# A change to a kernel

A Trainium2 kernel in Tile for eight cores. Each change is traced through the code before it is run; then its result is given, and at the end why.

## The inputs

From the reference program:

~~~python
kernel_name = 'mk_macaron_d1_jaxref_r8_d4d0e9'
~~~

The reference program's inputs, by name, type and shape, before any split over the cores:

~~~text
L0_attn_hidden_states: bfloat16 [2, 1024, 128]
L0_attn_mu_x: bfloat16 [128]
L0_attn_W_x1: bfloat16 [160, 128]
L0_attn_W_x2: bfloat16 [128, 160]
L0_attn_x_bias: bfloat16 [5, 128]
L0_attn_W_r: bfloat16 [64, 128]
L0_attn_W_k: bfloat16 [64, 128]
L0_attn_W_v: bfloat16 [128, 128]
L0_attn_W_g: bfloat16 [128, 128]
L0_attn_A_w: bfloat16 [64, 128]
L0_attn_B_w: bfloat16 [64, 64]
L0_attn_b_w: bfloat16 [64]
L0_attn_bonus: bfloat16 [4, 16]
L0_attn_gn_weight: bfloat16 [128]
L0_attn_gn_bias: bfloat16 [128]
L0_attn_W_o: bfloat16 [128, 128]
L0_ffn_router_w: bfloat16 [8, 128]
L0_ffn_w1: bfloat16 [8, 512, 128]
L0_ffn_b1: bfloat16 [8, 512]
L0_ffn_w2: bfloat16 [8, 128, 512]
L0_ffn_b2: bfloat16 [8, 128]
~~~

## The kernel

This version passes the check below. Parts that the changes do not touch are left out, as marked.

~~~python
import numpy as np
import ml_dtypes
import concourse.bass as bass
from concourse import masks, mybir
BF = mybir.dt.bfloat16
F32 = mybir.dt.float32
ALU = mybir.AluOpType
ACTF = mybir.ActivationFunctionType
PSUM = bass.MemoryType.PSUM
AX = mybir.AxisListType.X
GROUPS = [list(range(8))]
EPS = 1e-5
ONE = 96
def input_shard_spec():
    every = ("core_a", "core_b", "hbm")
    return {
        "L0_attn_hidden_states": ("core_a", ("core_b", "hbm"), None),
        "L0_ffn_w1": (every, None, None),
        "L0_ffn_w2": (every, None, None),
        "L0_ffn_b1": (every, None),
    }
def _constants():
    bf = ml_dtypes.bfloat16
    eye = np.eye(128)
    head = np.arange(128) // 32
    same = (head[:, None] == head[None, :]).astype(np.float64)
    center = eye - same / 32.0
    mean32 = same / 32.0
    vh = np.arange(128) // 64
    hk = (np.arange(128) % 64) // 16
    sel = np.zeros((128, 144))
    sel[np.arange(128), hk * 32 + vh * 16 + 15] = 1.0
    col_h = np.arange(128) // 32
    col_vh = (np.arange(128) % 32) // 16
    bmask = ((hk[:, None] == col_h[None, :]) & (vh[:, None] == col_vh[None, :])).astype(np.float64)
    hsum = (hk[:, None] == col_h[None, :]).astype(np.float64)
    dup = np.zeros((128, 128))
    dup[np.arange(64), np.arange(64)] = 1.0
    dup[np.arange(64), 64 + np.arange(64)] = 1.0
    rest = np.concatenate([center, mean32, bmask, hsum, dup, sel], axis=1)
    prev = np.zeros((8, 8))
    mask = np.zeros((8, 8))
    for r in range(8):
        if r % 4:
            prev[r, r - 1] = 1.0
        for q in range(8):
            mask[r, q] = float(q // 4 == r // 4 and q < r)
    return rest.astype(bf), prev.astype(bf), mask.astype(np.float32)
def kernel(tc, ins, outs):
    nc = tc.nc
    pe, ve, ac, gp, sy = nc.tensor, nc.vector, nc.scalar, nc.gpsimd, nc.sync
    I = {k.replace("L0_", ""): v for k, v in ins.items()}
    rest_np, prev_np, mask_np = _constants()
    rest_d = nc.inline_tensor(rest_np, name="c_rest")
    prev_d = nc.inline_tensor(prev_np, name="c_prev")
    mask_d = nc.inline_tensor(mask_np, name="c_mask")
    pid = sy.partition_id()
    from contextlib import ExitStack
    es = ExitStack()
    with es:
        cp = es.enter_context(tc.tile_pool(name="const", bufs=1))
        wk = es.enter_context(tc.tile_pool(name="work", bufs=2))
        pp = es.enter_context(tc.tile_pool(name="psum", bufs=1, space=PSUM))
        def sb(shape, dt, name):
            return cp.tile(shape, dt, name=name)
        def ps(name, shape, dt, tag, bufs):
            return pp.tile(shape, dt, name=name, tag=tag, bufs=bufs)
        def psA(name, shape=(128, 512), dt=F32):
            return ps(name, list(shape), dt, "A", 3)
        def psB(name, shape=(128, 512), dt=F32):
            return ps(name, list(shape), dt, "B", 2)
        def psC(name, shape=(128, 512), dt=F32):
            return ps(name, list(shape), dt, "C", 2)
        def psD(name, shape=(128, 256), dt=F32):
            return ps(name, list(shape), dt, "D", 1)
        xin = I["attn_hidden_states"]
        x0 = sb([128, 2, 128], BF, "x0")
# ... lines 78 to 89 left out
        gp.memset(b2n[:], 0.0)
        sy.dma_start(out=w1n[:], in_=I["ffn_w1"][0].rearrange("(p q) c -> p q c", q=4))
        sy.dma_start(out=w2n[:], in_=I["ffn_w2"][0])
        sy.dma_start(out=b1c[:], in_=I["ffn_b1"][0:1, :].rearrange("o (p q) -> (o p) q", q=4))
        sy.dma_start(out=x0[:].rearrange("p j c -> p (j c)"), in_=xin[0, :, :].rearrange("(p j) c -> p (j c)", j=2))
        sy.dma_start(out=rw[:], in_=I["ffn_router_w"][:, :])
        ac.preload_act_table_set("natural_log_exp_and_others")
        rest = sb([128, 784], BF, "rest")
        center = rest[:, 0:128]
        mean32 = rest[:, 128:256]
        bmask = rest[:, 256:384]
        hsum = rest[:, 384:512]
        dup = rest[0:64, 512:640]
        def sel(j):
            return rest[:, 640 + 15 - j:640 + 15 - j + 128]
        wx1a = sb([128, 128], BF, "wx1a")
        wx1b = sb([32, 128], BF, "wx1b")
        wx2 = sb([128, 160], BF, "wx2")
        wr = sb([64, 128], BF, "wr")
        wkk = sb([64, 128], BF, "wkk")
        wv = sb([128, 128], BF, "wv")
        wg = sb([128, 128], BF, "wg")
        aw = sb([64, 128], BF, "aw")
        bw = sb([64, 64], BF, "bw")
        wo = sb([128, 128], BF, "wo")
        vrow = sb([8, 128], BF, "vrow")
        brow = sb([2, 64], BF, "brow")
        prevsel = sb([8, 1], BF, "prevsel")
        rmask = sb([128, 8], F32, "rmask")
        sy.dma_start(out=vrow[0:1, :], in_=I["attn_mu_x"][:].unsqueeze(0))
        sy.dma_start(out=rest[:], in_=rest_d[:, :])
        sy.dma_start(out=wv[:], in_=I["attn_W_v"][:, :])
        sy.dma_start(out=vrow[1:6, :], in_=I["attn_x_bias"][:, :])
        sy.dma_start(out=wr[:], in_=I["attn_W_r"][:, :])
        sy.dma_start(out=wkk[:], in_=I["attn_W_k"][:, :])
        sy.dma_start(out=wg[:], in_=I["attn_W_g"][:, :])
        sy.dma_start(out=aw[:], in_=I["attn_A_w"][:, :])
        sy.dma_start(out=bw[:], in_=I["attn_B_w"][:, :])
        sy.dma_start(out=b2n[0:8, :], in_=I["ffn_b2"][:, :])
        sy.dma_start(out=brow[0:1, :], in_=I["attn_b_w"][:].unsqueeze(0))
        sy.dma_start(out=brow[1:2, :], in_=I["attn_bonus"][:, :].rearrange("h k -> (h k)").unsqueeze(0))
        sy.dma_start(out=vrow[6:7, :], in_=I["attn_gn_weight"][:].unsqueeze(0))
        sy.dma_start(out=vrow[7:8, :], in_=I["attn_gn_bias"][:].unsqueeze(0))
        sy.dma_start(out=wo[:], in_=I["attn_W_o"][:, :])
        sy.dma_start(out=prevsel[:], in_=prev_d[bass.ds(pid, 1), :].rearrange("o r -> r o"))
        sy.dma_start(out=rmask[:], in_=mask_d[bass.ds(pid, 1), :].broadcast_to([128, 8]))
        epst = sb([128, 1], F32, "epst")
        ve.memset(epst[:], EPS)
        ones64 = sb([128, 64], F32, "ones64")
        suf = sb([128, 4, 64], F32, "suf")
        pre = sb([128, 4, 64], F32, "pre")
        sstf = sb([128, 1058], BF, "sst")
        sst = sstf[:, 0:1056].rearrange("p (j b) -> p j b", b=66)
        pb = sb([128, 65], F32, "pb")
        dp = sb([128, 16], F32, "dp")
        xna = sb([128, 2, 128], BF, "xna")
        xnc = sb([128, 2, 128], BF, "xnc")
        o128 = sb([128, 128], BF, "o128")
        epsrow = [sb([128, 130], BF, f"epsrow{q}") for q in range(2)]
        halo_all = sb([8, 128], F32, "halo_all")
        recv = sb([128, 8, 16], F32, "recv")
        recvd = sb([128, 8], F32, "recvd")
        def warm(n, cols=512):
            pw_ = psD("p_warm", (128, 512))
            for _ in range(n):
                pe.matmul(pw_[:, 0:cols], dmy[:, 0:128], dmy[:, 0:cols], start=True, stop=True)
        def warmb(n, cols=256):
            if n:
                pw_ = psB("p_warmb")
                for _ in range(n):
                    pe.matmul(pw_[:, 0:cols], dmy[:, 0:128], dmy[:, 0:cols], start=True, stop=True)
        def w1t(e, fc):
            return wall[:, fc, e, 0:128]
        def w2t(e, fc):
            return wall[:, fc, e, 128:256]
        ET = mybir.EngineType
        every = sb([128, 8, 256], BF, "every")
        cc = es.enter_context(tc.collective(
            replica_groups=GROUPS, sems=13, shared_outs=[wall[:], halo_all[:], recvd[:], recv[:], every[:]]))
        def spread(k, dst, src, repeat="R p f -> S p R f"):
            inc = cc.remote_dma_broadcast_einops(dst, src, remote_sem=cc.sems[k], repeat=repeat)
            cc.wait_inc(cc.sems[k], inc, acquire=[dst])
        with tc.manual_schedule(engines={ET.PE, ET.Activation, ET.DVE, ET.Pool}):
            class FFN:
                def __init__(self, src, srct, tagn, g1):
                    self.src, self.srct, self.t, self.g1 = src, srct, tagn, g1
                    self.ht = {}
                    self.xt = {}
                    self.pr = {}
                    self.xs = None
                    self.banks = {}
                def scale(self, xn):
                    self.xn = xn
                    for j in range(2):
                        ve.tensor_scalar(xn[:, j, :], self.src[:, j * 128:(j + 1) * 128], self.mv[:, j, 0:1],
                                         self.rs[:, j:j + 1], op0=ALU.subtract, op1=ALU.mult)
                    ve.memset(xn[:, :, ONE:ONE + 1], 1.0)
                def logits(self):
                    t = self.t
                    pl = psC("p_l" + t)
                    for j in range(2):
                        pe.matmul(pl[:, j * 8:(j + 1) * 8], self.srct[:, j * 128:(j + 1) * 128], rwt[:], start=True, stop=True)
                    self.lg = pl[:, 0:16].rearrange("p (j e) -> p j e", j=2)
                def top(self, between=None):
                    t, lg = self.t, self.lg
                    self.m8 = m8 = wk.tile([128, 2, 8], F32, name="m8" + t)
                    self.ex = ex = wk.tile([128, 2, 8], F32, name="ex" + t)
                    self.sel2 = sel2 = wk.tile([128, 2, 8], F32, name="sel2" + t)
                    self.selp = selp = wk.tile([128, 2, 8], F32, name="selp" + t)
                    for j in range(2):
                        ve.max(m8[:, j, :], lg[:, j, :])
                    ve.tensor_tensor(ex[:], lg, m8[:, :, 0:1].broadcast_to([128, 2, 8]), ALU.subtract)
                    if between:
                        between()
                def top2(self):
                    lg, m8, sel2, selp = self.lg, self.m8, self.sel2, self.selp
                    ve.tensor_tensor(sel2[:], lg, m8[:, :, 1:2].broadcast_to([128, 2, 8]), ALU.is_ge)
                    ve.tensor_scalar(selp[:], sel2[:], 1e-9, None, op0=ALU.max)
                def exps(self):
                    for j in range(2):
                        ac.activation(self.ex[:, j], self.ex[:, j], ACTF.Exp, scale=self.rs[:, j:j + 1])
                def gates(self, scaled=False):
                    t, ex = self.t, self.ex
                    exp_ = wk.tile([128, 2, 8], F32, name="exp" + t)
                    exs = wk.tile([128, 2, 8], F32, name="exs" + t)
                    dn = wk.tile([128, 2], F32, name="dn" + t)
                    ve.tensor_tensor(exp_[:], ex[:], self.selp[:], ALU.mult)
                    ve.tensor_tensor(exs[:], ex[:], self.sel2[:], ALU.mult)
                    ve.tensor_reduce(dn[:].unsqueeze(2), exp_[:], AX, ALU.add)
                    ve.reciprocal(dn[:], dn[:])
                    self.exs = exs
                    self.g2 = g2 = wk.tile([128, 2, 8, 2], BF, name="g2" + t)
                    dr = dn
                    if scaled:
                        dr = wk.tile([128, 2], F32, name="dr" + t)
                        ve.tensor_tensor(dr[:], dn[:], self.rs[:], ALU.mult)
                    self.dr = dr
                    ve.tensor_tensor(g2[:], exs[:].unsqueeze(3).broadcast_to([128, 2, 8, 2]),
                                     dr[:].unsqueeze(2).unsqueeze(3).broadcast_to([128, 2, 8, 2]), ALU.mult)
                    gp.tensor_tensor(self.g1[:, :, 0:8], exs[:], dn[:].unsqueeze(2).broadcast_to([128, 2, 8]), ALU.mult)
                def gatest(self):
                    pg = self.pt3[:, 4:6]
                    for j in range(2):
                        pe.transpose(pg[:, j], self.g1[:, j, :], eye)
                    self.gt = wk.tile([128, 2, 128], BF, name="gt" + self.t)
                    ac.copy(self.gt[:], pg)
                def plain(self):
                    pt = psB("p_xp" + self.t, (128, 2, 128), BF)
                    for j in range(2):
                        pe.transpose(pt[:, j, :], self.xn[:, j, :], eye)
                    self.pt = pt
                def plain_copy(self):
                    self.xp = wk.tile([128, 256], BF, name="xp" + self.t)
                    ve.tensor_copy(self.xp[:], self.pt[:].rearrange("c j t -> c (j t)"))
                def gated(self):
                    self.xg = wk.tile([128, 2, 2, 128], BF, name="xg" + self.t)
                    for j in range(2):
                        ve.tensor_tensor(
                            self.xg[:, :, j].rearrange("p e (a d) -> p e a d", d=2),
                            self.xn[:, j, :].rearrange("p (a d) -> p a d", d=2).unsqueeze(1).broadcast_to([128, 2, 64, 2]),
                            self.g2[:, j, 6:8].unsqueeze(2).broadcast_to([128, 2, 64, 2]), ALU.mult)
                def gated_t(self):
                    self.pt3 = psC("p_xg" + self.t, (128, 6, 128), BF)
                    for j in range(2):
                        for e in range(2):
                            pe.transpose(self.pt3[:, e * 2 + j], self.xg[:, e, j, :], eye)
                def gated_copy(self):
                    xt = wk.tile([128, 2, 256], BF, name="xgt" + self.t)
                    ve.tensor_copy(xt[:].rearrange("p e (j t) -> p (e j) t", j=2), self.pt3[:, 0:4])
                    for e in range(2):
                        self.xt[6 + e] = xt[:, e, :]
                def h_mm(self, step, bank, cols=slice(0, 256)):
                    kind, fc, m = step
                    for q in range(2):
                        e = 2 * m + q
                        x = self.xp if kind == "P" else self.xt[e]
                        pe.matmul(bank[q][:, q * 256 + cols.start:q * 256 + cols.stop], w1t(e, fc), x[:, cols], start=True,
                                  stop=True)
                def h_bank(self, on_dve, other=psA):
                    p = psA("p_h" + self.t)
                    return (p, other("p_hs" + self.t) if on_dve == 2 else p)
                def h(self, k, step, on_dve):
                    h = wk.tile([128, 512], BF, name="h" + self.t, bufs=6)
# ... lines 273 to 305 left out
                def h_by_tokens(self, k, step, js=(0, 1)):
                    h = wk.tile([128, 512], BF, name="h" + self.t, bufs=6)
                    kind, fc, m = step
                    for j, ps in zip(js, (psA("p_h" + self.t), psB("p_hs" + self.t))):
                        for q in range(2):
                            e = 2 * m + q
                            x = self.xp if kind == "P" else self.xt[e]
                            pe.matmul(ps[:, q * 128:(q + 1) * 128], w1t(e, fc), x[:, j * 128:(j + 1) * 128], start=True, stop=True)
                        ac.activation(h[:].rearrange("p (q j t) -> p j q t", q=2, j=2)[:, j],
                                      ps[:, 0:256].rearrange("p (q t) -> p q t", q=2), ACTF.Relu)
                    self.ht[k] = h
                def acc_mm(self, j, w, rhs, last=False):
                    start = j not in self.accs
                    if start:
                        self.accs[j] = self.new_accs[j]()
                    pe.matmul(self.accs[j][:, 0:128], w, rhs, start=start, stop=last)
                def y_half(self, k, step, j, last=False):
                    kind, fc, m = step
                    for q in range(2):
                        w = self.ht[k][:, q * 256 + j * 128:q * 256 + (j + 1) * 128]
                        self.acc_mm(j, w, w2t(2 * m + q, fc), last and q == 1)
                def gate_add(self, m, gf, js=(0, 1)):
                    g0 = 0 if gf.shape[2] == 2 else 2 * m
                    for q in range(2):
                        xs = wk.tile([128, 256], F32, name=f"xq{q}" + self.t)
                        for j in js:
                            c = slice(j * 128, j * 128 + 128)
                            ve.scalar_tensor_tensor(xs[:, c], self.ys[m][:, q * 256 + j * 128:q * 256 + (j + 1) * 128],
                                                    gf[:, j, g0 + q:g0 + q + 1], self.xs[:, c], ALU.mult, ALU.add)
                        self.xs = xs
# ... lines 336 to 356 left out
                def first(self, order, on_dve):
                    for k in range(2):
                        self.banks[k] = self.h_bank(on_dve[k], psB)
                    for j in range(2):
                        for k in range(2):
                            self.h_mm(order[k], self.banks[k], slice(j * 128, j * 128 + 128))
                def run(self, order, on_dve, lag, before, after, y_first=(), stop=None):
                    self.started = False
                    for k in range(stop or len(order) + lag):
# ... lines 366 to 376 left out
                def gate_plain(self, m):
                    self.pr[m] = pr = wk.tile([128, 2, 2, 128], BF, name="pr" + self.t)
                    for j in range(2):
                        ve.tensor_tensor(pr[:, j].rearrange("p e (a d) -> p e a d", d=2),
                                         self.ys[m][:].rearrange("p (e j a d) -> p j e a d", e=2, j=2, d=2)[:, j],
                                         self.g2[:, j, 2 * m:2 * m + 2].unsqueeze(2).broadcast_to([128, 2, 64, 2]), ALU.mult)
                def pair_sum(self, m, en):
                    self.s_ = wk.tile([128, 256], BF, name="prs" + self.t, bufs=3)
                    pr = self.pr.pop(m)
                    en.tensor_tensor(self.s_[:].rearrange("p (j c) -> p j c", j=2), pr[:, :, 0], pr[:, :, 1], ALU.add)
                def total(self, en, res=None):
                    if res is None and self.xs is None:
                        self.xs = self.s_
                        return
                    xs = wk.tile([128, 256], F32 if res is not None else BF, name="xs" + self.t)
                    en.tensor_tensor(xs[:], self.s_[:], (self.xs or res)[:], ALU.add)
                    self.xs = xs
                def bias2(self):
                    for j in range(2):
                        pe.matmul(self.acc[:, j * 128:(j + 1) * 128], self.gt[:, j, :], b2n[:], start=False, stop=False)
            vec = sb([128, 10], F32, "vec")
            mu_x, gw, gbias, b_w, bonus = vec[:, 0:1], vec[:, 6:7], vec[:, 7:8], vec[:, 8:9], vec[:, 9:10]
            mux = sb([128, 1], F32, "mux")
            omux = sb([128, 1], F32, "omux")
# ... lines 401 to 417 left out
            def prep_early(part):
                if part == 0:
                    p = pre_ps[0] = psD("p_mux", (128, 512))
                    pe.matmul(p[:, 0:1], vrow[0:1, :], eye[0:1, 0:1], start=True, stop=True)
                    pe.matmul(p[:, 128:256], wx1a[:], eye, start=True, stop=True)
                    pe.matmul(p[:, 256:288], wx1b[:], eye[0:32, 0:32], start=True, stop=True)
                    return
                p = pre_ps[1] = psC("p_wx2")
                pe.matmul(p[:, 256:384], wv[:], center, start=True, stop=True)
                pe.matmul(p[:, 0:128], wx2[:, 0:128], eye, start=True, stop=True)
                pe.matmul(p[0:32, 128:256], wx2[:, 128:160], eye, start=True, stop=True)
            def prep_early_copy(part):
                p = pre_ps[1 - part]
                if part == 0:
                    ac.copy(wvct[:], p[:, 256:384])
                    ac.copy(x2a[:], p[:, 0:128])
                    ac.copy(x2z[0:32, 4], p[0:32, 128:256])
                    for n in range(4):
                        r = slice(n * 32, n * 32 + 32)
                        gp.tensor_copy(x2z[r, n], x2a[r, :])
                    wv4 = wvct[:].rearrange("c (h u j) -> c u j h", h=4, u=2)
                    for u in range(2):
                        gp.tensor_copy(wvr[:, :, u], wv4[:, u].unsqueeze(3).broadcast_to([128, 16, 4, 16]))
                    return
                ac.copy(mux[:], p[:, 0:1])
                ac.activation(omux[:], p[:, 0:1], ACTF.Copy, scale=-1.0, bias=1.0)
                ac.mul(wx1mt[:, 0:160], p[:, 128:288], mux[:])
                ac.mul(wx1at[:, 0:160], p[:, 128:288], omux[:])
            def prep_mid():
                p = psA("p_w3")
                pe.matmul(p[:, 0:128], wr[:], dup, start=True, stop=True)
                pe.matmul(p[:, 128:256], wkk[:], dup, start=True, stop=True)
                pe.matmul(p[:, 256:384], wg[:], eye, start=True, stop=True)
                return p
            def prep_late():
                p = psD("p_w4", (128, 512))
                pe.matmul(p[:, 384:448], aw[:], eye[0:64, 0:64], start=True, stop=True)
                pe.matmul(p[:, 448:456], vrow[:], eye[0:8, 0:8], start=True, stop=True)
                for h2 in range(2):
                    pe.matmul(p[h2 * 64:(h2 + 1) * 64, 456:458], brow[:], eye[0:2, 0:2], start=True, stop=True)
                pe.matmul(p[0:64, 0:128], bw[:], dup, start=True, stop=True)
                pe.matmul(p[:, 128:384], wo[:], ec[:], start=True, stop=True)
                return p
            x0f = x0[:].rearrange("p j c -> p (j c)")
            x0t = sb([128, 256], F32, "x0t")
# ... lines 463 to 469 left out
            gp.dma_start(out=wx2[:], in_=I["attn_W_x2"][:, :])
            gp.memset(o128[:], 1.0 / 128)
            eps_hi = float(ml_dtypes.bfloat16(EPS))
            gp.memset(epsrow[0][:], eps_hi)
            gp.memset(epsrow[1][:], EPS - eps_hi)
            gp.memset(ones64[:], 1.0)
            for q in range(2):
                gp.memset(g1p[q][:], 0.0)
            gp.memset(suf[:, 3, :], 1.0)
            gp.memset(pre[:, 0, :], 1.0)
            gp.memset(sstf[:, 0:1], 0.0)
            gp.memset(pb[:, 0:1], 1.0)
            gp.memset(dp[:, 8:16], 1.0)
            warm(4)
            warm(3, 256)
            ve.tensor_scalar(ctr, eye, -1.0 / 128, None, op0=ALU.add)
            for q in (slice(0, 1), slice(1, 4)):
                n = q.stop - q.start
                ve.tensor_tensor(w1d[:, q], w1n[:, q], w1n[:, q, ONE:ONE + 1].broadcast_to([128, n, 128]), ALU.subtract)
                ve.tensor_copy(w1d[:, q, ONE:ONE + 1], b1c[:, q].unsqueeze(2))
            w2q = w2n[:].rearrange("c (p q) -> c q p", q=4)
            parts = (slice(0, 1), slice(1, 4))
            pwa = [psA("p_wa0", (128, 1, 128), BF), psA("p_wa1", (128, 3, 128), BF)]
            pwb = [psB("p_wb0", (128, 1, 128), BF), psB("p_wb1", (128, 3, 128), BF)]
            st1 = wk.tile([128, 2, 6], F32, name="sta")
            f1.mv = wk.tile([128, 2, 2], F32, name="mva")
            f1.rs = wk.tile([128, 2], F32, name="rsa")
            def wst_mm(part):
                for n, fc in enumerate(range(4)[parts[part]]):
                    pe.transpose(pwa[part][:, n, :], w1d[:, fc, :], eye)
                for n, fc in enumerate(range(4)[parts[part]]):
                    pe.transpose(pwb[part][:, n, :], w2q[:, fc], eye)
            wst_mm(0)
            ve.tensor_copy(wst[:, 0, 0, :], pwa[0][:, 0])
            ac.mul(wst[:, 0, 1, :], pwb[0][:, 0], 0.5)
            ptx = psC("p_x0t", (128, 256), BF)
            for j in range(2):
                pe.transpose(ptx[:, j * 128:(j + 1) * 128], x0[:, j, :], eye)
            ac.copy(x0t[:], ptx[:])
            prw = psC("p_rw", (128, 8), BF)
            pe.transpose(prw[:], rw[:], eye[0:8, 0:8])
            ac.copy(rwp[:], prw[:])
            for j in range(2):
                ve.bn_stats(st1[:, j, :], x0[:, j, :])
# ... lines 514 to 517 left out
            pe.matmul(prw[:, 0:8], ctr, rwp[:], start=True, stop=True)
            ac.copy(rwt[:], prw[:, 0:8])
            ac.activation(f1.rs[:], f1.mv[:, :, 1], ACTF.Ln, bias=epst[:])
            ac.activation(f1.rs[:], f1.rs[:], ACTF.Exp, scale=-0.5)
            ve.tensor_copy(wst[:, 1:4, 0, :], pwa[1][:])
            ve.tensor_scalar(wst[:, 1:4, 1, :], pwb[1][:], 0.5, None, op0=ALU.mult)
            for fc in range(4):
                spread(fc, wall[:, fc], wst[:, fc].rearrange("p a f -> p (a f)"))
# ... lines 526 to 546 left out
            order = ([("P", fc, m) for fc in range(2) for m in range(3)] + [("P", fc, m) for m in range(3) for fc in (2, 3)]
                     + [("G", fc, 3) for fc in range(4)])
            def zeros():
                gp.memset(cf[64:128], 0.0)
                gp.memset(d4z[:], 0.0)
            def half_b2():
                gp.tensor_scalar(b2n[:], b2n[:], 0.5, None, op0=ALU.mult)
            def gated1():
                f1.gated_t()
                f1.gated_copy()
            gf1 = sb([128, 2, 6], F32, "gf1")
            gp.tensor_tensor(gf1[:], f1.exs[:, :, 0:6], f1.dr[:].unsqueeze(2).broadcast_to([128, 2, 6]), ALU.mult)
            f1.xs = x0f
            relu1 = [0, 0, 0, 0, 1, 0, 1, 0, 1, 0, 0, 0, 0, 0, 0]
            f1.run(order, relu1, 2,
                   {2: [f1.gated], 5: [gated1], 8: [f1.gatest]},
                   {2: [lambda: prep_early_copy(0)], 6: [lambda: prep_early_copy(1), half_b2],
                    9: [lambda: f1.gate_add(0, gf1, (1, 0)), zeros], 11: [lambda: f1.gate_add(1, gf1, (1, 0))]},
                   (3,), stop=12)
            x1 = sb([128, 256], F32, "x1")
            x1c = sb([128, 2, 128], F32, "x1c")
            x1h = [sb([128, 2, 128], BF, f"x1h{q}") for q in range(2)]
            st = wk.tile([128, 2, 6], F32, name="stb")
            mv = wk.tile([128, 2, 2], F32, name="mvb")
            rs = wk.tile([128, 2], F32, name="rsb")
            def x1_half(j):
                q = slice(j * 128, (j + 1) * 128)
                ve.tensor_tensor(x1[:, q], f1.accs[j][:, 0:128], f1.xs[:, q], ALU.add)
                if j:
                    spread(4, halo_all[:], x1[127:128, 128:256], "R p f -> S (R p) f")
            f1.tail(order, relu1, gf1, (1, 0), x1_half)
            for j in (1, 0):
                ve.bn_stats(st[:, j, :], x1[:, j * 128:(j + 1) * 128])
            for j in (1, 0):
                ve.bn_aggr(mv[:, j, :], st[:, j, :])
            pw3 = prep_mid()
            pw4 = prep_late()
            ac.copy(w3t[:, 0:384], pw3[:, 0:384])
            ac.activation(rs[:], mv[:, :, 1], ACTF.Ln, bias=epst[:])
            ac.copy(vec[:], pw4[:, 448:458])
            ac.activation(rs[:], rs[:], ACTF.Exp, scale=-0.5)
            ac.copy(awt[:, 0:64], pw4[:, 384:448])
            ac.preload_act_table_set("exp_and_others")
            xa = sb([128, 2, 128], BF, "xa")
            warmb(9)
            hst = sb([8, 6], F32, "hst")
            hmv = sb([8, 2], F32, "hmv")
            hrs = sb([8, 1], F32, "hrs")
            hal = sb([128, 1], BF, "hal")
            ve.bn_stats(hst[:], halo_all[:])
            ve.bn_aggr(hmv[:], hst[:])
            hve = sb([8, 1], F32, "hve")
            ve.tensor_scalar(hve[:], hmv[:, 1:2], EPS, None, op0=ALU.add)
            gp.tensor_tensor(hrs[:], hve[:], mhalf[:], ALU.pow)
            gp.tensor_tensor(psr[0:8], prevsel[:], hrs[:], ALU.mult)
            ve.tensor_scalar(halc[0:8], halo_all[:], hmv[:, 0:1], None, op0=ALU.subtract)
            for j in (1, 0):
                ve.tensor_scalar(xa[:, j, :], x1[:, j * 128:(j + 1) * 128], mv[:, j, 0:1], rs[:, j:j + 1],
                                 op0=ALU.subtract, op1=ALU.mult)
            pt = [psC(f"p_xat{j}", (128, 128), BF) for j in range(2)]
            for j in (1, 0):
# ... lines 608 to 612 left out
            for j in range(2):
                gp.tensor_scalar(x1c[:, j], x1[:, j * 128:(j + 1) * 128], mv[:, j, 0:1], None, op0=ALU.subtract)
            gp.tensor_copy(x1h[0][:], x1c[:])
            gp.tensor_tensor(x1h[1][:], x1c[:], x1h[0][:], ALU.subtract)
            phl = psB("p_halo")
            pe.matmul(phl[:, 0:1], halc[:], psr[:], start=True, stop=True)
            dt_ = sb([128, 256], BF, "dt")
            ve.tensor_copy(hal[:], phl[:, 0:1])
            ve.tensor_copy(wo2[:], pw4[:, 128:384])
            ve.tensor_tensor(dt_[:, 64:256], xat[:, 0:192], xat[:, 64:256], ALU.subtract)
            ve.tensor_tensor(dt_[:, 1:64], xat[:, 192:255], xat[:, 1:64], ALU.subtract)
            ve.tensor_tensor(dt_[:, 0:1], hal[:], xat[:, 0:1], ALU.subtract)
            pz = psA("p_z0")
            pz1 = psA("p_z1")
# ... lines 627 to 637 left out
            def mu_mm(n, tile_):
                pms[n] = tile_
                pe.matmul(tile_[:, 0:256], x2z[:, n], (zt0 if n < 4 else zt1)[:], start=True, stop=True)
            def m_dve(n):
                ve.scalar_tensor_tensor(ms[n][:], pms[n][:, 0:256], vec[:, 1 + n:2 + n], dt_[:], ALU.add, ALU.mult)
            xv = sb([128, 256], BF, "xv")
            vct = sb([128, 256], BF, "vct")
# ... lines 645 to 654 left out
            def vr_mm(jj, tile_):
                pvr[jj] = tile_
                for q in range(2):
                    pe.matmul(tile_[:, q * 256:(q + 1) * 256], wvr[:, jj * 2 + q].rearrange("c u h k -> c (u h k)"), xv[:],
                              start=True, stop=True)
            def vr_ev(jj, copy):
                copy(vr[:, jj * 2:jj * 2 + 2, :], pvr[jj][:].rearrange("p (j t) -> p j t", j=2))
            d01 = pre[:, 2, :]
            d23 = suf[:, 1, :]
            d12 = sb([128, 64], F32, "d12")
            d4 = sb([128, 64], F32, "d4")
            k4 = sb([128, 4, 64], BF, "k4")
            q4 = sb([128, 4, 64], BF, "q4")
            qc = sb([128, 4, 64], BF, "qc")
            k4f = k4[:].rearrange("p i b -> p (i b)")
            cu = sb([64, 256], BF, "cu")
            cq = sb([64, 128], F32, "cq")
            cr = sb([64, 64], F32, "cr")
            qh, kh = qtf[0:64], ktf[0:64]
            qs = sb([128, 16, 4, 64], BF, "qs")
            pay = sb([128, 16], F32, "pay")
            coef = sb([128, 8], F32, "coef")
            e2 = sb([128, 14], F32, "e2")
            e4 = sb([128, 12], F32, "e4")
            def kv_mul(en, lo, n):
                en.tensor_tensor(kv[:, lo:lo + n, :], vr[:, lo:lo + n, :], k4f.unsqueeze(1).broadcast_to([128, n, 256]),
                                 ALU.mult)
            pkv = {}
            def kv_sum(g):
                pkv[g] = psB(f"p_kv{g}", (128, 4, 66))
                for i in range(4):
                    pe.matmul(pkv[g][:, :, 0:64], eye, kv[:, g * 4:g * 4 + 4, i * 64:(i + 1) * 64], start=i == 0, stop=False)
                pe.matmul(pkv[g][:, :, 64:66], dmy[:, 0:128], dmy[:, 0:8], start=False, stop=True)
            def scan(g):
                ve.tensor_tensor_scan(sstf[:, 1 + g * 264:265 + g * 264], d4z[:].rearrange("p j b -> p (j b)"),
                                      pkv[g][:].rearrange("p j b -> p (j b)"), 0.0, ALU.mult, ALU.add)
            def qs_mul(g, en):
                st_ = sst[:, g * 4:g * 4 + 4, 0:64]
                en.tensor_tensor(qs[:, g * 4:g * 4 + 4], q4[:].unsqueeze(1).broadcast_to([128, 4, 4, 64]),
                                 st_.unsqueeze(2).broadcast_to([128, 4, 4, 64]), ALU.mult)
            def qs_out(g, start=False):
                for j in range(g * 4, g * 4 + 4):
                    pe.matmul(oc[:], sel(j), qs[:, j].rearrange("p i b -> p (i b)"), start=start and j == g * 4, stop=False)
            HV = (slice(128, 256), slice(0, 128))
            pw = [psD("p_w1a", (128, 512)), psC("p_w1b")]
            for n, hv in enumerate(HV):
                pe.matmul(pw[n][:, 0:128], awt, xat[:, hv], start=True, stop=False)
            pw2 = [psC("p_w2a"), None]
            mu_mm(1, psB("p_mu1"))
            mu_mm(3, psA("p_mu3"))
# ... lines 705 to 707 left out
            for hv in HV:
                ve.scalar_tensor_tensor(ms[1][:, hv], pms[1][:, hv], vec[:, 2:3], dt_[:, hv], ALU.add, ALU.mult)
            m_dve(3)
            ve.tensor_tensor(xv[:], ms[3][:], xat[:], ALU.add)
            u2 = sb([128, 256], BF, "u2")
            ac.activation(u2[:], pms[2][:, 0:256], ACTF.Identity, bias=vec[:, 3:4])
# ... lines 714 to 740 left out
            for n in range(2):
                vr_ev(n, ac.copy)
            gp.tensor_tensor(d4[:], suf[:, 0, :], dec[:, 0, :], ALU.mult)
            gp.tensor_copy(d4z[:, :, 1:64], d4[:, 1:64].unsqueeze(1).broadcast_to([128, 4, 63]))
            gp.tensor_copy(pre[:, 1, :], dec[:, 0, :])
            gp.tensor_tensor(d01, dec[:, 0, :], dec[:, 1, :], ALU.mult)
            gp.tensor_tensor(pre[:, 3, :], d12[:], dec[:, 0, :], ALU.mult)
            pq = psC("p_q")
            pe.matmul(pq[:, 0:256], wrt, xat[:], start=True, stop=False)
            pe.matmul(pq[:, 0:256], wrt, ms[0][:], start=False, stop=True)
            vr_mm(4, psA("p_vr4"))
            vr_mm(5, psA("p_vr5"))
            ac.copy(qtf, pq[:, 0:256])
            for n in range(2, 6):
                vr_ev(n, ac.copy)
            kv_mul(ve, 0, 4)
            kv_sum(0)
            ve.tensor_copy(ktf, pk[:, 0:256])
            kv_mul(ve, 4, 4)
            gp.tensor_tensor(q4[:], qt[:], pre[:], ALU.mult)
            kv_mul(gp, 8, 2)
            vr_mm(6, psA("p_vr6"))
            vr_mm(7, psA("p_vr7"))
            vr_ev(6, ac.copy)
            vr_ev(7, ac.copy)
            ac.mul(cu[:], pq[0:64, 0:256], bonus[0:64])
            kv_sum(1)
            scan(0)
            ve.tensor_tensor_scan(pb[:, 1:65], d4[:], ones64[:], 1.0, ALU.mult, ALU.mult)
            gp.tensor_tensor(cf[0:64, 256:448], qh[:, 64:256], kh[:, 0:192], ALU.mult)
            spread(5, recvd[:].unsqueeze(2), pb[:, 64:65])
            gp.tensor_tensor(cf[0:64, 0:256], cu[:], kh, ALU.mult)
            kv_mul(ve, 10, 2)
            kv_sum(2)
            pv = psC("p_v")
            pe.matmul(pv[:, 0:256], wvct[:], xv[:], start=True, stop=True)
            ac.copy(vct[:], pv[:, 0:256])
            ac.preload_act_table_set("silu_and_others")
            pg = psC("p_gg")
            pe.matmul(pg[:, 0:256], wgt, xat[:], start=True, stop=False)
            pe.matmul(pg[:, 0:256], wgt, ms[4][:], start=False, stop=True)
            sl = sb([128, 256], BF, "sl")
            sgw = sb([128, 256], BF, "sgw")
            sgb = sb([128, 256], BF, "sgb")
            ac.activation(sl[:], pg[:, 0:256], ACTF.Silu)
            scan(1)
            kv_mul(ve, 12, 4)
            kv_sum(3)
            qs_mul(0, gp)
            scan(2)
            ve.scalar_tensor_tensor(dp[:, 0:8], recvd[:], 1.0, rmask[:], ALU.subtract, ALU.mult)
            qs_mul(1, ve)
            ve.tensor_scalar(dp[:, 0:8], dp[:, 0:8], 1.0, None, op0=ALU.add)
            scan(3)
            pc0 = psA("p_c0")
            pe.matmul(pc0[:, 0:448], hsum, cf[:, 0:448], start=True, stop=True)
            cb = sb([128, 640], BF, "cb")
            ac.copy(cb[:, 0:448], pc0[:, 0:448])
            ac.copy(pay[:], sst[:, :, 64])
            ac.preload_act_table_set("natural_log_exp_and_others")
            spread(6, recv[:], pay[:])
            gp.tensor_tensor(cq[:], qh[:, 128:256], kh[:, 0:128], ALU.mult)
            gp.tensor_tensor(cr[:], qh[:, 192:256], kh[:, 0:64], ALU.mult)
            gp.tensor_tensor(cf[0:64, 448:576], cq[:], decf[0:64, 64:192], ALU.mult)
            gp.tensor_tensor(cf[0:64, 576:640], cr[:], d12[0:64, :], ALU.mult)
            ve.tensor_tensor(e2[:], dp[:, 1:15], dp[:, 2:16], ALU.mult)
            px2t = [psA("p_x2t0"), None]
            px2 = psA("p_x2")
            def seed_x2t(j):
                for q in range(2):
                    pe.matmul(px2t[j][:, 0:128], x1h[q][:, j], eye, start=q == 0, stop=False)
            def seed_eps(p, n):
                for q in range(2):
                    pe.matmul(p[:, 0:n], o128[:], epsrow[q][:, 0:n], start=q == 0, stop=False)
            seed_x2t(0)
            pvar = [psC("p_var0"), None]
            seed_eps(pvar[0], 128)
            pvr2 = [psC("p_vr20"), None]
            seed_eps(pvr2[0], 129)
            oc = psD("p_oc")
            qs_out(1, True)
            px2t[1] = psB("p_x2t1")
            seed_x2t(1)
            qs_out(0)
            pvar[1] = psA("p_var1")
            seed_eps(pvar[1], 128)
            qs_mul(2, ve)
            ve.tensor_tensor(e4[:], e2[:, 0:12], e2[:, 2:14], ALU.mult)
            qs_out(2)
            qs_mul(3, ve)
            ve.tensor_tensor(coef[:], e4[:, 0:8], e4[:, 4:12], ALU.mult)
            pc1 = psB("p_c1")
            pe.matmul(pc1[:, 0:192], hsum, cf[:, 448:640], start=True, stop=True)
            ac.copy(cb[:, 448:640], pc1[:, 0:192])
            ac.activation(sgb[:].rearrange("p (j b i) -> p i j b", i=2, j=2), sl[:].rearrange("p (i j b) -> p i j b", i=2, j=2),
                          ACTF.Copy, scale=gbias)
            ac.mul(sgw[:], sl[:], gw)
            gp.tensor_tensor(qc[:], q4[:], pb[:, 0:64].unsqueeze(1).broadcast_to([128, 4, 64]), ALU.mult)
            qs_out(3)
            pvr2[1] = psB("p_vr21")
            cv = sb([128, 640], BF, "cv")
            ve.tensor_tensor(cv[:, 0:256], cb[:, 0:256], vct[:], ALU.mult)
            ve.tensor_tensor(coef[:], coef[:], rmask[:], ALU.mult)
            ve.tensor_tensor(cv[:, 256:448], cb[:, 256:448], vct[:, 0:192], ALU.mult)
            sc = sb([128, 16, 8], F32, "sc")
            ve.tensor_tensor(sc[:], recv[:].rearrange("p r j -> p j r"), coef[:].unsqueeze(1).broadcast_to([128, 16, 8]),
                             ALU.mult)
            si = sb([128, 16], F32, "si")
            ve.tensor_reduce(si[:].unsqueeze(2), sc[:], AX, ALU.add)
            ve.tensor_tensor(cv[:, 448:576], cb[:, 448:576], vct[:, 0:128], ALU.mult)
            sib = sb([128, 8, 16], BF, "sib")
            ve.tensor_tensor(sib[:], bmask.rearrange("p (a j) -> p a j", j=16), si[:].unsqueeze(1).broadcast_to([128, 8, 16]),
                             ALU.mult)
            gp.tensor_tensor(cv[:, 576:640], cb[:, 576:640], vct[:, 0:64], ALU.mult)
            pe.matmul(oc[:], eye, cv[:, 0:256], start=False, stop=False)
            pe.matmul(oc[:, 64:256], eye, cv[:, 256:448], start=False, stop=False)
            pe.matmul(oc[:, 128:256], eye, cv[:, 448:576], start=False, stop=False)
            pe.matmul(oc[:, 192:256], eye, cv[:, 576:640], start=False, stop=False)
            pe.matmul(oc[:], sib[:].rearrange("p a j -> p (a j)"), qc[:].rearrange("p i b -> p (i b)"), start=False, stop=True)
            sq = sb([128, 2, 128], BF, "sq")
            rg = sb([128, 2, 128], F32, "rg")
            ocg = sb([128, 256], F32, "ocg")
            yt = sb([128, 2, 128], BF, "yt")
            def halves(ap):
                return ap.rearrange("p (i j b) -> p j i b", i=2, j=2)
            for j in range(2):
                ac.activation(sq[:, j].rearrange("p (i b) -> p i b", i=2), halves(oc[:])[:, j], ACTF.Square)
# ... lines 868 to 893 left out
            rs2 = sb([128, 2], F32, "rs2")
            f2 = FFN(None, x2t, "c", g1p[1])
            f2.rs, f2.xn, f2.xp = rs2, xnc, xpc
            ONES = slice(ONE, ONE + 1)
            for j in range(2):
# ... lines 899 to 901 left out
                gp.tensor_copy(xpc[:, q], x2t[:, q])
            ve.tensor_tensor(xnc[:], px2v[:, 1], x1c[:], ALU.add)
            ve.tensor_tensor(x2[:].rearrange("p (j c) -> p j c", j=2), px2v[:, 0], x1[:].rearrange("p (j c) -> p j c", j=2),
                             ALU.add)
            for j in range(2):
                pe.matmul(pvr2[j][:, 0:128], o128[:], sq2[:, j], start=False, stop=False)
# ... lines 908 to 917 left out
            def token_std():
                ac.activation(rs2[:], lnt[:], ACTF.Exp, scale=-0.5)
                ac.activation(xnc[:, :, ONE], lnt[:], ACTF.Exp, scale=0.5)
                f2.exps()
                f2.gates(True)
                gp.tensor_tensor(gf[:], f2.exs[:, :, 4:6], f2.dr[:].unsqueeze(2).broadcast_to([128, 2, 2]), ALU.mult)
            f2.top()
            f2.ys = {}
# ... lines 926 to 928 left out
            def gated2():
                f2.gated_t()
                f2.gated_copy()
# ... lines 932 to 940 left out
            def out_half(j):
                ve.tensor_tensor(yo[:, tok[j]], f2.accs[j][:, 0:128], f2.xs[:, tok[j]], ALU.add)
            f2.tail(order, relu2, gf, (0, 1), out_half)
            rows = [slice(0, 32), slice(32, 80), slice(80, 128)]
# ... lines 945 to 950 left out
~~~

## The check

Each version is built for the chip and then run in the instruction-level simulator with its race detector on. The run must end, and the outputs must be finite and agree with the reference within bounds. A version can fail by a data race, a semaphore race, a deadlock, NaN or inf, wrong values, a read of memory that it has not written, or a refusal by the build. The simulator fills memory that was never written with NaN and refuses most reads of bytes that still belong to an earlier tile. Tile gives a tile its slot at its first write; tiles of one tag take their slots in the order in which the code first writes them, while other ready work may be reordered; a deadlock over slots is found when the kernel is built.

## Change 1, to the kernel above

~~~diff
--- before.py
+++ after.py
@@ -39,22 +39,21 @@
     dup[np.arange(64), 64 + np.arange(64)] = 1.0
     rest = np.concatenate([center, mean32, bmask, hsum, dup, sel], axis=1)
     prev = np.zeros((8, 8))
-    mask = np.zeros((8, 8))
+    follows = (np.arange(8) % 4 != 0).astype(np.float32)[:, None]
     for r in range(8):
         if r % 4:
             prev[r, r - 1] = 1.0
-        for q in range(8):
-            mask[r, q] = float(q // 4 == r // 4 and q < r)
-    return rest.astype(bf), prev.astype(bf), mask.astype(np.float32)
+    return rest.astype(bf), prev.astype(bf), follows
 def kernel(tc, ins, outs):
     nc = tc.nc
     pe, ve, ac, gp, sy = nc.tensor, nc.vector, nc.scalar, nc.gpsimd, nc.sync
     I = {k.replace("L0_", ""): v for k, v in ins.items()}
-    rest_np, prev_np, mask_np = _constants()
+    rest_np, prev_np, follows_np = _constants()
     rest_d = nc.inline_tensor(rest_np, name="c_rest")
     prev_d = nc.inline_tensor(prev_np, name="c_prev")
-    mask_d = nc.inline_tensor(mask_np, name="c_mask")
+    follows_d = nc.inline_tensor(follows_np, name="c_follows")
     pid = sy.partition_id()
+    pid_ve = ve.partition_id()
     from contextlib import ExitStack
     es = ExitStack()
     with es:
@@ -115,7 +114,7 @@
         vrow = sb([8, 128], BF, "vrow")
         brow = sb([2, 64], BF, "brow")
         prevsel = sb([8, 1], BF, "prevsel")
-        rmask = sb([128, 8], F32, "rmask")
+        follows = sb([128, 1], F32, "follows")
         sy.dma_start(out=vrow[0:1, :], in_=I["attn_mu_x"][:].unsqueeze(0))
         sy.dma_start(out=rest[:], in_=rest_d[:, :])
         sy.dma_start(out=wv[:], in_=I["attn_W_v"][:, :])
@@ -132,7 +131,7 @@
         sy.dma_start(out=vrow[7:8, :], in_=I["attn_gn_bias"][:].unsqueeze(0))
         sy.dma_start(out=wo[:], in_=I["attn_W_o"][:, :])
         sy.dma_start(out=prevsel[:], in_=prev_d[bass.ds(pid, 1), :].rearrange("o r -> r o"))
-        sy.dma_start(out=rmask[:], in_=mask_d[bass.ds(pid, 1), :].broadcast_to([128, 8]))
+        sy.dma_start(out=follows[:], in_=follows_d[bass.ds(pid, 1), :].broadcast_to([128, 1]))
         epst = sb([128, 1], F32, "epst")
         ve.memset(epst[:], EPS)
         ones64 = sb([128, 64], F32, "ones64")
@@ -141,7 +140,10 @@
         sstf = sb([128, 1058], BF, "sst")
         sst = sstf[:, 0:1056].rearrange("p (j b) -> p j b", b=66)
         pb = sb([128, 65], F32, "pb")
-        dp = sb([128, 16], F32, "dp")
+        dp = sb([128, 16, 8], F32, "dp")
+        hs = sb([128, 130], F32, "hs")
+        hr = sb([128, 16, 8], F32, "hr")
+        bmaskf = sb([128, 128], BF, "bmaskf")
         xna = sb([128, 2, 128], BF, "xna")
         xnc = sb([128, 2, 128], BF, "xnc")
         o128 = sb([128, 128], BF, "o128")
@@ -479,7 +481,8 @@
             gp.memset(pre[:, 0, :], 1.0)
             gp.memset(sstf[:, 0:1], 0.0)
             gp.memset(pb[:, 0:1], 1.0)
-            gp.memset(dp[:, 8:16], 1.0)
+            gp.memset(dp[:], 0.0)
+            gp.memset(hs[:, 0:1], 0.0)
             warm(4)
             warm(3, 256)
             ve.tensor_scalar(ctr, eye, -1.0 / 128, None, op0=ALU.add)
@@ -581,6 +584,7 @@
                 ve.bn_aggr(mv[:, j, :], st[:, j, :])
             pw3 = prep_mid()
             pw4 = prep_late()
+            ac.mul(bmaskf[:], bmask, follows[:])
             ac.copy(w3t[:, 0:384], pw3[:, 0:384])
             ac.activation(rs[:], mv[:, :, 1], ACTF.Ln, bias=epst[:])
             ac.copy(vec[:], pw4[:, 448:458])
@@ -668,14 +672,11 @@
             qc = sb([128, 4, 64], BF, "qc")
             k4f = k4[:].rearrange("p i b -> p (i b)")
             cu = sb([64, 256], BF, "cu")
-            cq = sb([64, 128], F32, "cq")
-            cr = sb([64, 64], F32, "cr")
+            cq = sb([64, 128], BF, "cq")
+            cr = sb([64, 64], BF, "cr")
             qh, kh = qtf[0:64], ktf[0:64]
             qs = sb([128, 16, 4, 64], BF, "qs")
             pay = sb([128, 16], F32, "pay")
-            coef = sb([128, 8], F32, "coef")
-            e2 = sb([128, 14], F32, "e2")
-            e4 = sb([128, 12], F32, "e4")
             def kv_mul(en, lo, n):
                 en.tensor_tensor(kv[:, lo:lo + n, :], vr[:, lo:lo + n, :], k4f.unsqueeze(1).broadcast_to([128, n, 256]),
                                  ALU.mult)
@@ -756,6 +757,7 @@
             kv_mul(ve, 0, 4)
             kv_sum(0)
             ve.tensor_copy(ktf, pk[:, 0:256])
+            ve.tensor_tensor_scan(pb[:, 1:65], d4[:], ones64[:], 1.0, ALU.mult, ALU.mult)
             kv_mul(ve, 4, 4)
             gp.tensor_tensor(q4[:], qt[:], pre[:], ALU.mult)
             kv_mul(gp, 8, 2)
@@ -763,17 +765,18 @@
             vr_mm(7, psA("p_vr7"))
             vr_ev(6, ac.copy)
             vr_ev(7, ac.copy)
-            ac.mul(cu[:], pq[0:64, 0:256], bonus[0:64])
             kv_sum(1)
             scan(0)
-            ve.tensor_tensor_scan(pb[:, 1:65], d4[:], ones64[:], 1.0, ALU.mult, ALU.mult)
             gp.tensor_tensor(cf[0:64, 256:448], qh[:, 64:256], kh[:, 0:192], ALU.mult)
             spread(5, recvd[:].unsqueeze(2), pb[:, 64:65])
+            kv_mul(ve, 10, 2)
+            ve.tensor_scalar(cu[:], qh, bonus[0:64], None, op0=ALU.mult)
             gp.tensor_tensor(cf[0:64, 0:256], cu[:], kh, ALU.mult)
-            kv_mul(ve, 10, 2)
             kv_sum(2)
             pv = psC("p_v")
             pe.matmul(pv[:, 0:256], wvct[:], xv[:], start=True, stop=True)
+            ac.copy(dp[:].rearrange("p j (g r) -> p j g r", g=2)[:, :, :, 1:4],
+                    recvd[:].rearrange("p (g r) -> p g r", g=2)[:, :, 1:4].unsqueeze(1).broadcast_to([128, 16, 2, 3]))
             ac.copy(vct[:], pv[:, 0:256])
             ac.preload_act_table_set("silu_and_others")
             pg = psC("p_gg")
@@ -788,10 +791,10 @@
             kv_sum(3)
             qs_mul(0, gp)
             scan(2)
-            ve.scalar_tensor_tensor(dp[:, 0:8], recvd[:], 1.0, rmask[:], ALU.subtract, ALU.mult)
             qs_mul(1, ve)
-            ve.tensor_scalar(dp[:, 0:8], dp[:, 0:8], 1.0, None, op0=ALU.add)
             scan(3)
+            ve.tensor_tensor(cq[:], qh[:, 128:256], kh[:, 0:128], ALU.mult)
+            ve.tensor_tensor(cr[:], qh[:, 192:256], kh[:, 0:64], ALU.mult)
             pc0 = psA("p_c0")
             pe.matmul(pc0[:, 0:448], hsum, cf[:, 0:448], start=True, stop=True)
             cb = sb([128, 640], BF, "cb")
@@ -799,11 +802,8 @@
             ac.copy(pay[:], sst[:, :, 64])
             ac.preload_act_table_set("natural_log_exp_and_others")
             spread(6, recv[:], pay[:])
-            gp.tensor_tensor(cq[:], qh[:, 128:256], kh[:, 0:128], ALU.mult)
-            gp.tensor_tensor(cr[:], qh[:, 192:256], kh[:, 0:64], ALU.mult)
             gp.tensor_tensor(cf[0:64, 448:576], cq[:], decf[0:64, 64:192], ALU.mult)
             gp.tensor_tensor(cf[0:64, 576:640], cr[:], d12[0:64, :], ALU.mult)
-            ve.tensor_tensor(e2[:], dp[:, 1:15], dp[:, 2:16], ALU.mult)
             px2t = [psA("p_x2t0"), None]
             px2 = psA("p_x2")
             def seed_x2t(j):
@@ -825,10 +825,8 @@
             pvar[1] = psA("p_var1")
             seed_eps(pvar[1], 128)
             qs_mul(2, ve)
-            ve.tensor_tensor(e4[:], e2[:, 0:12], e2[:, 2:14], ALU.mult)
             qs_out(2)
             qs_mul(3, ve)
-            ve.tensor_tensor(coef[:], e4[:, 0:8], e4[:, 4:12], ALU.mult)
             pc1 = psB("p_c1")
             pe.matmul(pc1[:, 0:192], hsum, cf[:, 448:640], start=True, stop=True)
             ac.copy(cb[:, 448:640], pc1[:, 0:192])
@@ -840,17 +838,14 @@
             pvr2[1] = psB("p_vr21")
             cv = sb([128, 640], BF, "cv")
             ve.tensor_tensor(cv[:, 0:256], cb[:, 0:256], vct[:], ALU.mult)
-            ve.tensor_tensor(coef[:], coef[:], rmask[:], ALU.mult)
             ve.tensor_tensor(cv[:, 256:448], cb[:, 256:448], vct[:, 0:192], ALU.mult)
-            sc = sb([128, 16, 8], F32, "sc")
-            ve.tensor_tensor(sc[:], recv[:].rearrange("p r j -> p j r"), coef[:].unsqueeze(1).broadcast_to([128, 16, 8]),
-                             ALU.mult)
-            si = sb([128, 16], F32, "si")
-            ve.tensor_reduce(si[:].unsqueeze(2), sc[:], AX, ALU.add)
+            ve.tensor_copy(hr[:], recv[:].rearrange("p r j -> p j r"))
             ve.tensor_tensor(cv[:, 448:576], cb[:, 448:576], vct[:, 0:128], ALU.mult)
+            ve.tensor_tensor_scan(hs[:, 1:129], dp[:].rearrange("p j r -> p (j r)"), hr[:].rearrange("p j r -> p (j r)"), 0.0,
+                                  ALU.mult, ALU.add)
             sib = sb([128, 8, 16], BF, "sib")
-            ve.tensor_tensor(sib[:], bmask.rearrange("p (a j) -> p a j", j=16), si[:].unsqueeze(1).broadcast_to([128, 8, 16]),
-                             ALU.mult)
+            ve.tensor_tensor(sib[:], bmaskf[:].rearrange("p (a j) -> p a j", j=16),
+                             hs[:, 0:128].rearrange("p (j r) -> p r j", r=8)[:, bass.ds(pid_ve, 1), :].broadcast_to([128, 8, 16]), ALU.mult)
             gp.tensor_tensor(cv[:, 576:640], cb[:, 576:640], vct[:, 0:64], ALU.mult)
             pe.matmul(oc[:], eye, cv[:, 0:256], start=False, stop=False)
             pe.matmul(oc[:, 64:256], eye, cv[:, 256:448], start=False, stop=False)
~~~

### Trace

1. The hunks, in order.
 - `_constants` returns `follows`, shape (8, 1) fp32, instead of the 8x8 `mask`.
 - `follows_d` replaces `mask_d`, and `pid_ve = ve.partition_id()` is new.
 - Tile `rmask` [128, 8] becomes `follows` [128, 1], with its DMA on sync.
 - `dp` grows to [128, 16, 8]. `hs` [128, 130], `hr` [128, 16, 8] and `bmaskf` [128, 128] are new.
 - The `dp` memset now covers the whole tile with 0.0, and `hs[:, 0:1]` is set to 0.
 - `ac.mul(bmaskf...)` is added after `prep_late`.
 - `cq` and `cr` become BF; `coef`, `e2` and `e4` go.
 - The `pb` scan moves up, before `kv_mul(ve, 4, 4)`.
 - `cu` moves from ACT reading `pq` to DVE reading `qh`, and `kv_mul(ve, 10, 2)` moves ahead of it.
 - `ac.copy` of `recvd` into `dp` is new.
 - The two `dp` operations on DVE go.
 - The `cq` and `cr` products move from Pool to DVE.
 - The `e2`, `e4`, `coef`, `sc` and `si` operations go.
 - `hr` copy, `hs` scan and a `sib` read at offset `pid_ve` replace them. No pool tag or semaphore index changes.

2. Is the new recurrence the old sum? Formerly `e2[i]=dp[i+1]*dp[i+2]`, `e4[i]` is the product of dp[i+1..i+4], and `coef[i]` of dp[i+1..i+8]. Here dp[q] was recvd[q] where the mask is 1, otherwise 1. So coef[q] for core r was the product of recvd over q < q' < r within the group, masked to q < r. The state was the sum of coef[q]*recv[q].
 Now the scan runs state = dp*state + hr over the flat index j*8 + r, the same op order that `scan(g)` uses (`ALU.mult, ALU.add`). The result for flat index n lands at hs[n+1].

3. Trips by hand, j = 0.
 - Index 0: dp is 0, so the state is recv[0], at hs[1].
 - Index 1: recvd[1]*recv[0] + recv[1], at hs[2].
 - Index 2: recvd[2]*(that) + recv[2], at hs[3].
 - Index 4: dp is 0, a restart with recv[4], at hs[5].
 Core 1 reads hs[1] = recv[0], old value coef[0] = 1 times recv[0]. Core 3 reads hs[3] = d2*d1*r0 + d2*r1 + r2, the old sum. Core 6 reads hs[6] = d5*r4 + r5, again the old sum.
 For the last j = 15, core 7 reads hs[127], which holds the result of flat index 126, group position 2. That matches as well.

4. What do cores 0 and 4 read? Core 0 reads hs[j*8]: hs[0] for j = 0, and the full state of the second group of j-1 otherwise. Core 4 reads the first group's final state. Neither may contribute. `follows` is 0 for r%4 == 0, so `bmaskf` is all zeros there and the finite value is multiplied away. A NaN at hs[0] would survive a zero product, but `gp.memset(hs[:, 0:1], 0.0)` closes that.

5. Which bytes of `dp` are live? `gp.memset(dp[:], 0.0)` fills all 128 columns. The ACT copy writes positions 1, 2, 3 of each group of four: destination [128, 16, 2, 3], strides 8, 4, 1. The source is `recvd` as [128, 2, 3] with a zero step over 16. The shapes agree, and partition plus three free dims fits the 4-D operand form. `Copy` needs no particular table: the Trainium skill's ScalarE page states copy is filler in every set.

6. Does the ACT copy of `recvd` hang or read too early? `spread(5, ...)` stands earlier in the code, with `cc.wait_inc(..., acquire=[dst])` naming `recvd`, and it is sent from `pb[:, 64:65]`. The copy therefore depends on arrivals from every core.
 Could a peer fail to send because its ACT is waiting? The send needs the `pb` scan (DVE), which needs `d4` (Pool) and the early memset of `ones64`. The Pool instruction before the spread needs `qh` (ACT, `ac.copy(qtf, ...)`) and `kh` (DVE). All of these precede the ACT copy in each engine's order. No peer's send lies behind its own `recvd` wait, so the wait is met.

7. Does the moved `pb` scan stall DVE for ever? Its input `d4` is written by `gp.tensor_tensor(d4[:], ...)`, several lines above. That Pool instruction uses `suf` and `dec`, produced earlier still, and nothing from `kv_mul(ve, 4, 4)`. Every dependency points backwards in the code, so in-order engines make no cycle.

8. The `cu` move. `ve.tensor_scalar(cu[:], qh, bonus[0:64], ...)` reads `qh = qtf[0:64]`, the ACT copy of `pq[:, 0:256]`, with the same 256 columns. The result differs by one bf16 rounding. The Pool product into `cf[0:64, 0:256]` stays after it. `pq` loses a late reader, so its C slot frees sooner and `p_v` is helped. `kv_sum(2)` reads kv 8 to 11, all written above it. Its B slot waits for the release by `scan(0)`, which precedes on DVE.

9. `cq` and `cr` on DVE: inputs `qh` and `kh` both start at partition 0, so the two-quadrant warning of the Trainium skill's VectorE page does not apply. Pool then reads bf16 `cq` with `decf`. `cf` is bf16-sized work feeding a matmul, so a further rounding of about 2^-9 on these terms is small against the existing ones. The products no longer follow `spread(6)` on Pool but come before it on DVE; their only readers are the two `cf` lines below.

10. `bmaskf`: `ac.mul(bmaskf[:], bmask, follows[:])` has the [128, 1] fp32 scalar form of `ac.mul(wx1mt..., mux[:])`. `follows` is filled by sync from `follows_d[bass.ds(pid, 1), :]`, a [1, 1] element broadcast to [128, 1]. `rest` is loaded long before. Column order (a 8)(j 16) matches the `sib` view.

11. `hr` and the scan. `recv` is [128, 8, 16], so the transposed view is [128, 16, 8], equal to `hr`. All eight slots were read by the old `sc` product, so all are delivered. The scan's three operands are 128 elements of fp32 SBUF: `hs[:, 1:129]` inside 130, `dp` flat, `hr` flat. No overlap exists between output and inputs.

12. The register-held operand. `hs[:, 0:128]` viewed as [128, 8, 16] has steps 1 and 8. Slicing at `pid_ve` gives [128, 1, 16], broadcast to [128, 8, 16] with step 0. The value is taken on DVE itself, not borrowed from sync's `pid`, so the register belongs to the engine that uses it. The highest element is 15*8 + 7 = 127, inside the slice and written by the scan. Partition still comes from dim 0, and the register moves only the free offset. The Trainium skill's PSUM page speaks of register-held offsets on VectorE operands reaching the chip, so such operands exist.
 Is the read ordered after the scan on the same engine? A tile access with a moving offset lies within `hs[:, 0:128]`, whose writers are the scan and the memset, and Tile inserts the wait.

13. Left names: the printed lines contain no further use of `rmask`, `coef`, `e2`, `e4`, `sc` or `si`. SBUF growth per partition is near 1 KiB, with `sc` and `si` removed.

14. Weighing. The arithmetic, masks, initialisation and cross-core order hold on the printed lines. The riskiest new access is the `sib` read at `bass.ds(pid_ve, 1)`: the build may treat a dynamic DVE operand specially. It is closed by `pid_ve = ve.partition_id()` and the full coverage of hs[0..127] by memset and scan. The forecast is a pass, with a build refusal as the remaining risk.

Verdict before the run: it passes the check (chance of passing: 83 in 100).

### Result

The version passed the check.

## Why change 1 passed

A near version read memory that it had not written, or went out of bounds:

~~~text
concourse.bass_interp.WorkerFailure: Worker process crashed during simulation: 2 (exit code 1), 3 (exit code 1), 4 (exit code 1), 6 (exit code 1), 8 (exit code 1)
Worker 2 raised RuntimeError: Attempt to read data for sbuf tensor cq_653 (id: 147) accessed memory that's uninitialized
(The other workers' errors are in this exception's `raised`, and on stderr.)
~~~

From that version to this one:

~~~diff
--- before.py
+++ after.py
@@ -794,4 +794,6 @@
             qs_mul(1, ve)
             scan(3)
+            ve.tensor_tensor(cq[:], qh[:, 128:256], kh[:, 0:128], ALU.mult)
+            ve.tensor_tensor(cr[:], qh[:, 192:256], kh[:, 0:64], ALU.mult)
             pc0 = psA("p_c0")
             pe.matmul(pc0[:, 0:448], hsum, cf[:, 0:448], start=True, stop=True)
@@ -803,6 +805,4 @@
             gp.tensor_tensor(cf[0:64, 448:576], cq[:], decf[0:64, 64:192], ALU.mult)
             gp.tensor_tensor(cf[0:64, 576:640], cr[:], d12[0:64, :], ALU.mult)
-            ve.tensor_tensor(cq[:], qh[:, 128:256], kh[:, 0:128], ALU.mult)
-            ve.tensor_tensor(cr[:], qh[:, 192:256], kh[:, 0:64], ALU.mult)
             px2t = [psA("p_x2t0"), None]
             px2 = psA("p_x2")
~~~

The easiest place to break was the move of the `cq` and `cr` products from Pool to DVE. Their only printed readers are `gp.tensor_tensor(cf[0:64, 448:576], cq[:], ...)` and `gp.tensor_tensor(cf[0:64, 576:640], cr[:], ...)`. In the passing version `ve.tensor_tensor(cq[:], ...)` and its `cr` twin stand right after `scan(3)`, before both readers, so the read-after-write dependency exists and Pool waits for DVE.

The near version differs only in those two lines, placed below the `cf` lines. The reader then came before any writer in the code. No later line could order it, because dependencies are taken from earlier accesses and the later write becomes a write-after-read. The message says this by name: `sbuf tensor cq_653` "accessed memory that's uninitialized". It names `cq` only; `cr` likely would have failed the same way (not run).

The deciding rule is that a tile's writer must precede its reader in the code as traced. It follows from the Tile model, and the simulator's refusal in the message bears it out. In the earlier kernel both products were Pool lines already above the `cf` lines, which protected them. On a chip the near version would likely use whatever those SBUF bytes held before (not run).

The rest holds: zeros at positions 0 and 4 of `dp` restart the scan, and `bmaskf` is zero on cores 0 and 4.

The trace in hindsight. The deciding step was 9: it placed the `cq` and `cr` products before "the two `cf` lines below", exactly what the near version lacked, although step 14 ranked the `sib` read as riskier.

One step is false. Step 13 says "growth per partition is near 1 KiB". Recounted in unpadded bytes: `dp` +448, `hs` +520, `hr` +512, `bmaskf` +256, `follows` for `rmask` −28, `cq` −256, `cr` −128, `coef` −32, `e2` −56, `e4` −48, `sc` −512, `si` −64, which is 612.

The recurrence indices of steps 2 to 4 recount correctly. Step 8's remark that `p_v` is helped is not shown by the printed lines: tag C has two slots, so `p_v` may take the slot of an earlier C tile rather than that of `p_q`. Steps 8 and 9 assume the dtypes of `qtf` and `cf`, whose declarations are not printed; step 13's name check covers printed lines only.

The pass settles the build's acceptance of the `pid_ve` operand and the bf16 rounding against the bounds.

To carry over. When a product moves to another engine, check that its line still stands above every line that reads the tile, since Tile takes dependencies from the order of the code.
